# A change to a kernel

A Trainium2 kernel in raw Bass. Each change is traced through the code before it is run; then its result is given, and at the end why.

## The inputs

From the reference program:

~~~python
kernel_name = 'mk_vit_tower_cls_d4_tok_img1024_r4_e944b1'
~~~

The reference program's inputs, by name, type and shape:

~~~text
x: float32 [8, 256, 256, 1]
cls_tok: float32 [1, 1, 256]
L0_tok_Wa: float32 [1024, 1]
L0_tok_ba: float32 [1]
L0_tok_Wd1: float32 [3072, 3]
L0_tok_bd1: float32 [3]
L0_tok_Wd2: float32 [12288, 3]
L0_tok_bd2: float32 [3]
L0_tok_Wd3: float32 [49152, 3]
L0_tok_bd3: float32 [3]
L0_attn_Wk: float32 [64, 256]
L0_attn_Wv: float32 [64, 256]
L0_attn_Wq: float32 [64, 256]
L0_attn_Wg: float32 [1, 256]
L0_attn_bg: float32 [1]
L0_attn_Wo: float32 [256, 64]
L0_ffn_norm_scale: float32 [256]
L0_ffn_w_router: float32 [8, 256]
L0_ffn_w_up: float32 [8, 1024, 256]
L0_ffn_w_down: float32 [8, 256, 512]
L1_attn_Wq_down: float32 [256, 1024]
L1_attn_Wk_down: float32 [256, 1024]
L1_attn_Wv_down: float32 [256, 1024]
L1_attn_Wq_up_c: float32 [64, 8]
L1_attn_Wq_up_e: float32 [64, 8]
L1_attn_Wk_up_c: float32 [64, 8]
L1_attn_Wk_up_e: float32 [64, 8]
L1_attn_Wv_up: float32 [64, 16]
L1_attn_Wc: float32 [256, 256]
L1_ffn_w_router: float32 [16, 256]
L1_ffn_gate_up_proj: float32 [16, 256, 1024]
L1_ffn_down_proj: float32 [16, 512, 256]
L1_ffn_w_gate: float32 [512, 256]
L1_ffn_w_up: float32 [512, 256]
L1_ffn_w_down: float32 [256, 512]
L2_attn_Win_f: float32 [1024, 256]
L2_attn_convw_f: float32 [512, 4]
L2_attn_convb_f: float32 [512]
L2_attn_Wx_f: float32 [80, 512]
L2_attn_Wdt_f: float32 [512, 16]
L2_attn_bdt_f: float32 [512]
L2_attn_Alog_f: float32 [512, 32]
L2_attn_Dp_f: float32 [512]
L2_attn_Wout_f: float32 [256, 512]
L2_attn_ln_g_f: float32 [256]
L2_attn_ln_b_f: float32 [256]
L2_attn_Win_b: float32 [1024, 256]
L2_attn_convw_b: float32 [512, 4]
L2_attn_convb_b: float32 [512]
L2_attn_Wx_b: float32 [80, 512]
L2_attn_Wdt_b: float32 [512, 16]
L2_attn_bdt_b: float32 [512]
L2_attn_Alog_b: float32 [512, 32]
L2_attn_Dp_b: float32 [512]
L2_attn_Wout_b: float32 [256, 512]
L2_attn_ln_g_b: float32 [256]
L2_attn_ln_b_b: float32 [256]
L2_attn_Wfuse: float32 [256, 512]
L2_attn_bfuse: float32 [256]
L2_ffn_gate_w: float32 [8, 256]
L2_ffn_down_w: float32 [8, 64, 256]
L2_ffn_down_b: float32 [8, 64]
L2_ffn_up_w: float32 [8, 256, 64]
L2_ffn_up_b: float32 [8, 256]
L3_attn_W_Q: float32 [256, 256]
L3_attn_W_K: float32 [256, 256]
L3_attn_W_V: float32 [256, 256]
L3_attn_W_K_prime: float32 [256, 256]
L3_attn_W_O: float32 [256, 256]
L3_attn_alpha: float32 []
L3_ffn_router_w: float32 [32, 256]
L3_ffn_router_b: float32 [32]
L3_ffn_weights1: float32 [32, 256, 64]
L3_ffn_bias1: float32 [32, 64]
L3_ffn_weights2: float32 [32, 64, 256]
L3_ffn_bias2: float32 [32, 256]
~~~

## The kernel

This version passes the check below. Parts that the changes do not touch are left out, as marked.

~~~python
from contextlib import ExitStack
import numpy as np
import concourse.bass as bass
from concourse import mybir
F32 = mybir.dt.float32
BF16 = mybir.dt.bfloat16
U32 = mybir.dt.uint32
ALU = mybir.AluOpType
ACT = mybir.ActivationFunctionType
AX = mybir.AxisListType.X
P = 128
B = 8
# ... lines 13 to 19 left out
class Turn:
    def __init__(self, i, per, credit=0):
        self.i, self.per, self.credit = i, per, credit
    def __call__(self, n):
        return self.i * self.per + (n + self.credit)
def signal(nc, ctx, name):
    return ctx.enter_context(nc.semaphore(name))
class Link:
    def __init__(self, eng, sem):
        self.eng, self.sem, self.i, self.per, self.k, self.done = eng, sem, None, 0, 0, 0
    def __call__(self, ins):
        ins.then_inc(self.sem, 1)
        self.k += 1
        at = self.done + self.k
        self.eng.wait_ge(self.sem, at if self.i is None else self.i * self.per + at)
# ... lines 35 to 69 left out
def section_tokens(nc, k, img, wa, wd, tok_b):
    rows = [IMG >> l for l in range(4)]
    cols = [8 >> l for l in range(4)]
    BB = 2
    G = 32
    with ExitStack() as ctx:
        sb = lambda name, shape: ctx.enter_context(nc.sbuf_tensor("tok_" + name, shape, F32))
        pix = sb("pix", [P, BB, cols[0], rows[0]])
        lo = sb("lo", [P, BB, cols[1], rows[0]])
        hi = sb("hi", [P, BB, cols[1], rows[0]])
# ... lines 80 to 97 left out
        with nc.Block() as block:
            @block.sync
            def _(sp):
                sp.dma_start(pix[:], img).then_inc(img_in, 16)
                for g in range(4):
                    for l in (1, 2, 3):
                        sp.dma_start(w[l][G * g:G * g + G], wd[l]).then_inc(w_in, 16)
                    sp.dma_start(wca[G * g:G * g + G], wa).then_inc(w_in, 16)
                sp.dma_start(bias[:], tok_b.partition_broadcast(P)).then_inc(w_in, 16)
# ... lines 107 to 118 left out
            def _(act):
                act.wait_ge(logits, 1)
                nc.scalar.activation(ex[:], lg[:], ACT.Exp).then_inc(exped, 1)
            @block.vector
            def _(dve):
# ... lines 124 to 133 left out
                for l in (1, 2, 3):
                    R, N = cols[l], rows[l]
                    L, Hh = lo[:, :, 0:R, 0:2 * N], hi[:, :, 0:R, 0:2 * N]
# ... lines 137 to 149 left out
                dve.wait_ge(w_in, 16 * 17)
                for j, l in enumerate((3, 2, 1)):
                    n = 3 * cols[l] * rows[l]
                    for bb in range(BB):
                        for s in range(3):
                            at = j * 6 + bb * 3 + s
# ... lines 156 to 173 left out
                nc.vector.tensor_tensor(lg3, lg3, mx[:].unsqueeze(2).broadcast_to([P, 6, 3]), ALU.subtract).then_inc(logits, 1)
# ... lines 175 to 181 left out
                for bb in range(BB):
                    nc.vector.tensor_scalar_mul(low[3][:, bb], low[3][:, bb], ex[:, 18 + bb:19 + bb])
                    for j, l in enumerate((3, 2, 1)):
                        for s in range(3):
                            at = j * 6 + bb * 3 + s
                            last = nc.vector.tensor_scalar_mul(det[l][:, bb, s], det[l][:, bb, s], ex[:, at:at + 1])
                link(last)
                for l in (3, 2, 1):
                    R, N = cols[l], rows[l]
# ... lines 191 to 199 left out
                    for bb in range(BB):
                        L, Hh = lo[:, bb, 0:R, 0:2 * N], hi[:, bb, 0:R, 0:2 * N]
# ... lines 202 to 209 left out
def layer_norm(nc, k, block, after=None):
# ... lines 211 to 235 left out
    def scalar(act):
# ... lines 237 to 242 left out
        def root(i):
# ... lines 244 to 248 left out
            nc.scalar.activation(rstd[:], rstd[:], ACT.Exp, scale=-0.5).then_inc(k.ln_std, 1)
# ... lines 250 to 254 left out
    def vector(dve, use=None):
        def center(i):
            dve.wait_ge(k.ln_mean, i + 1)
            nc.vector.tensor_tensor(k.x[:, :, i, :], k.h[:, :, i, :], ps[:, 0, 0:T].unsqueeze(1).broadcast_to([P, C, T]), ALU.subtract).then_inc(k.ln_cent, 1)
        def normalize(i):
            dve.wait_ge(k.ln_std, i + 1)
            nc.vector.tensor_tensor(k.x[:, :, i, :], k.x[:, :, i, :], rstd[:].unsqueeze(1).broadcast_to([P, C, T]), ALU.mult).then_inc(k.ln_free, 1)
# ... lines 262 to 271 left out
def section_memory(nc, k, wqv, wk, wg, bg, wo):
# ... lines 273 to 276 left out
    with ExitStack() as ctx:
        sb = lambda name, shape: ctx.enter_context(nc.sbuf_tensor("mem_" + name, shape, F32))
# ... lines 279 to 295 left out
        with nc.Block() as block:
            @block.sync
            def _(sp):
                for dst, src in ((w_g[:], wg), (nbg[:], bg.partition_broadcast(P)), (w_qv[:], wqv), (w_k[:], wk), (w_o[:], wo)):
                    sp.dma_start(dst, src).then_inc(s["w_in"], 16)
# ... lines 301 to 310 left out
            def _(pe):
                def gate_row(i):
                    if i == 0:
                        pe.wait_ge(s["w_ready"], 1)
# ... lines 315 to 368 left out
                pe.wait_ge(s["w_in"], 16 * 5)
# ... lines 370 to 382 left out
            def _(act):
# ... lines 384 to 395 left out
                def decay(i):
                    act.wait_ge(s["cols"], i + 1)
                    nc.scalar.activation(dec[:, i % 2, :], dec[:, i % 2, :], ACT.Exp).then_inc(s["decays"], 1)
                def take_reads(i):
# ... lines 400 to 402 left out
                    nc.scalar.mul(reads[:], p_r[0:M, 0:T], SC).then_inc(s["reads_out"], 1)
                ln_scalar(act)
                act.wait_ge(s["w_ready"], 1)
                act.wait_ge(s["z_done"], 1)
                nc.scalar.activation(gate[:], p_z[0:B, 0:T], ACT.Exp, bias=nbg[0:B, :], scale=-1.0).then_inc(s["exp_gate"], 1)
# ... lines 408 to 419 left out
            def _(dve):
                link = Link(dve, k.dve_link)
                def columns(i):
                    dve.wait_ge(s["spread"], i + 1)
                    nc.vector.tensor_scalar(dec[:, i % 2, 0:T], p_c[:, 0:T], ccol[:, 0, i:i + 1], 0.0, ALU.subtract, ALU.min)
                    nc.vector.tensor_scalar(dec[:, i % 2, T:S3], p_c[:, P:T], ccol[:, 1, i:i + 1], 0.0, ALU.subtract, ALU.min).then_inc(s["cols"], 1)
# ... lines 426 to 438 left out
                dve.wait_ge(s["w_in"], 16 * 5)
                nc.vector.tensor_copy(w_gd[:, :, 0:B * B:B + 1], w_g[:].unsqueeze(2).broadcast_to([P, C, B]))
                nc.vector.tensor_scalar_mul(nbg[:], nbg[:], -1.0).then_inc(s["w_ready"], 1)
# ... lines 442 to 501 left out
def section_attention(nc, k, tag, causal, scale, con, w_q, w_k, w_v, w_o, fold=None, rope=None, w_k2=None, alpha=None):
# ... lines 503 to 506 left out
    with ExitStack() as ctx:
        sb = lambda name, shape, dt=F32: ctx.enter_context(nc.sbuf_tensor(tag + "_" + name, shape, dt))
# ... lines 509 to 524 left out
        maskb, eyeb = sb("maskb", [P, 2, 3 * P], BF16), sb("eyeb", [P, P], BF16)
# ... lines 526 to 553 left out
        with nc.Block() as block:
            @block.sync
            def _(sp):
                ld = lambda dst, src: sp.dma_start(dst, src).then_inc(s["w_in"], 16)
# ... lines 558 to 576 left out
            def _(pool):
                def last_token(i):
# ... lines 579 to 581 left out
                    nc.gpsimd.tensor_copy(xl[:, i % 2], k.x[:, :, i, T - 1:T].broadcast_to([P, C, HEADS])).then_inc(s["xl_in"], 1)
                def last_value(i):
# ... lines 584 to 586 left out
                    nc.gpsimd.tensor_tensor(vlb[:, i % 2, :, :, 0:DH], vr[:, i % 2].rearrange("p (g j d) -> p g j d", j=J4, d=DH),
                                            eye16.rearrange("p (g j) -> p g j", j=J4).unsqueeze(3).broadcast_to([HEADS, G, J4, DH]), ALU.mult).then_inc(s["vl_in"], 1)
# ... lines 589 to 613 left out
            def _(pe):
# ... lines 615 to 625 left out
                pe.wait_ge(s["w_in"], 16 * n_in)
# ... lines 627 to 661 left out
                def scores(u, a, jp):
# ... lines 663 to 677 left out
                    for t in range(2):
                        for o in range(2):
                            if row:
                                j = 2 * jp + o
                                r = slice(32 * j, 32 * j + 32)
                                at, w = (t * P, (t + 1) * P) if causal else (t * 256, 256)
                                ins1 = nc.tensor.matmul(dst1[:, o, at:at + w], q[r, b1, t * P:t * P + P], kk[r, b1, a, 0:w], start=not causal, stop=not causal or t == 1)
                        for o in range(2):
                            if col:
                                j = 2 * (1 - jp) + o
                                r = slice(32 * j, 32 * j + 32)
                                at, q0 = (t * 256, t * P) if causal else (t * 256, 0)
# ... lines 690 to 758 left out
                def last_out(i):
# ... lines 760 to 879 left out
            def _(dve):
# ... lines 881 to 887 left out
                for v in range(2):
                    nc.vector.tensor_copy(vlb[:, v, :, :, DH:32], eye16.rearrange("p (g j) -> p g j", j=J4).unsqueeze(3).broadcast_to([HEADS, G, J4, 32 - DH]))
                ins = nc.vector.tensor_copy(eyeb[:], k.ident[:])
                dve.wait_ge(s["w_in"], 16 * n_in)
# ... lines 892 to 922 left out
                def row_maxima(u, a, jp):
                    done(dve, "s1", u, a, jp)
                    src = bank("s1", u, a, jp)
                    js = slice(2 * jp, 2 * jp + 2)
                    if causal:
                        if u >= 2:
                            read_out(dve, "m", u - 2)
                        nc.vector.tensor_reduce(mp[:, u % 2, 0, js, MR], src[:, :, 0:P], AX, ALU.max)
                        ins = nc.vector.tensor_reduce(mp[:, u % 2, 1, js, MR], src[:, :, P:3 * P], AX, ALU.max)
                    else:
                        ins = nc.vector.tensor_reduce(mxr[:, a, js, :], src.rearrange("p o (t s) -> p o t s", t=2), AX, ALU.max)
# ... lines 934 to 983 left out
                def take_last_out(i):
                    done(dve, "lo", i)
                    released(nc.vector.tensor_tensor(lm[:, :, :, 0:DH], bank("lo", i)[0:HEADS, 0, 0:D].rearrange("p (g j d) -> p g j d", j=J4, d=DH),
                                                     eye16.rearrange("p (g j) -> p g j", j=J4).unsqueeze(3).broadcast_to([HEADS, G, J4, DH]), ALU.mult), "lo", i)
# ... lines 988 to 1019 left out
DI, NS_, RK, KC = 512, 32, 16, 4
DJ = DI // P
NQ_ = 8
QN = NS_ // NQ_
TU = T + KC - 1
def section_mamba(nc, k, con, dirs, bfuse):
    UN = 2 * B
    L = T - 1
    with ExitStack() as ctx:
        sb = lambda name, shape, dt=F32: ctx.enter_context(nc.sbuf_tensor("ssm_" + name, shape, dt))
        ps = lambda name, shape: ctx.enter_context(nc.psum_tensor("ssm_" + name, shape, F32))
        w_in, w_x = sb("win", [P, C, 2 * DI]), sb("wx", [P, DJ, 2 * NS_ + RK])
        w_dt = sb("wdt", [2 * NS_ + RK, DI])
        w_out, w_fu = sb("wout", [P, 2, DJ, D]), sb("wfu", [P, C, D])
        w_mid, skip = sb("wmid", [P, 2, DJ]), sb("skip", [P, 2, DJ, P])
        cols = sb("cols", [P, 2, DJ, KC + 3])
# ... lines 1036 to 1042 stand in the diff
        rank = sb("rank", [2 * NS_ + RK, T])
        cb = sb("cb", [P, NS_, L])
        eyeb = sb("eyeb", [3 * NS_, NS_], BF16)
        da = sb("da", [P, 2, NQ_, L])
        hs = sb("hs", [P, 2, NQ_, L])
        hc = sb("hc", [P, 2, NQ_, L])
        bc_l = sb("bcl", [P, 2, 2, NS_])
        h_l = sb("hl", [P, 2, DJ, NS_])
        da_l, t_l = sb("dal", [P, DJ, NS_]), sb("tl", [P, DJ, NS_])
        y_l = sb("yl", [P, 2, DJ])
        e1, e2 = sb("e1", [P, DJ, T]), sb("e2", [P, DJ, T])
# ... lines 1054 to 1068 stand in the diff
                body(2 * m + 1, 1, 0, 0, 0)
                body(2 * m + 2, 0, 0, 0, 0)
            body(B - 1, 1, 0, 0, 1)
            body(B, 0, 1, 0, 1)
            with eng.Fori(0, B // 2 - 1) as m:
                body(2 * m + (B + 1), 1, 1, 1, 1)
                body(2 * m + (B + 2), 0, 1, 1, 1)
            body(UN - 1, 1, 1, 1, None)
        def per_unit(eng, sem, u, per):
            n = [0]
            def link(ins):
                n[0] += 1
                assert n[0] <= per
                ins.then_inc(sem, 1)
                eng.wait_ge(sem, u * per + n[0])
            return link
        with nc.Block() as block:
            @block.sync
            def _(sp):
                f, b = dirs
# ... lines 1089 to 1096 stand in the diff
                for dst, src in ((w_in[:], b["win"]), (w_x[:], b["wx"]), (w_dt[2 * NS_:], b["wdt"])):
                    sp.dma_start(dst, src).then_inc(s["in_back"], 16)
                sp.wait_ge(s["f_done"], B)
                sp.dma_start(w_fu[:], b["wfu"]).then_inc(s["out_back"], 16)
            @block.gpsimd
            def _(pool):
                pool.wait_ge(k.ln_free, B + 1)
                pool.sem_inc(s["hc_done"], 4)
                def take(u, d):
                    dst = k.xb[:, :, 0:T] if d == 0 else k.xb[:, :, T - 1::-1]
                    nc.gpsimd.tensor_copy(dst, k.x[:, :, bass.ds(image(u, d), 1), :].rearrange("p c o t -> p c (o t)")).then_inc(s["x_in"], 1)
                def lead(v):
                    nc.gpsimd.memset(e2[:, :, 0:3], 0.0)
                    nc.gpsimd.memset(dt2[:, v, :, 0:2], 0.0)
                    nc.gpsimd.memset(dtu2[:, v, :, 0:1], 0.0).then_inc(s["lead"], 1)
                def taps(u, v, pair):
                    link = per_unit(pool, s["conv_link"], u * 2 + pair, KC - 1)
                    pool.wait_ge(s["proj_free"], Turn(u, 8, 2)(2 * pair + 2))
                    j = slice(2 * pair, 2 * pair + 2)
                    for src in (e2[:, j], dt2[:, v, j], dtu2[:, v, j]):
                        link(nc.gpsimd.tensor_tensor(e1[:, j], e1[:, j], src, ALU.add))
                def cut(u, m):
# ... lines 1119 to 1135 stand in the diff
                    link = per_unit(pool, s["last_link"], u, 4)
                    nc.gpsimd.tensor_tensor(y_l[:, 1, :], uc2[:, v, :, L], cols[:, d, :, KC + 2], ALU.mult)
                    over_j = lambda ap: ap.unsqueeze(1).broadcast_to([P, DJ, NS_])
                    link(nc.gpsimd.tensor_tensor(t_l[:], dtu2[:, v, :, L:T].broadcast_to([P, DJ, NS_]), over_j(bc_l[:, v, 0]), ALU.mult))
                    pool.wait_ge(s["decay_l"], u + 1)
                    settle(pool, k)
                    link(nc.gpsimd.tensor_tensor(h_l[:, v], h_l[:, v], da_l[:], ALU.mult))
                    link(nc.gpsimd.tensor_tensor(t_l[:], t_l[:], h_l[:, v], ALU.add))
                    nc.gpsimd.tensor_tensor(t_l[:], t_l[:], over_j(bc_l[:, v, 1]), ALU.mult).then_inc(s["sum_l"], 1)
                def last_gate(u, v):
                    pool.wait_ge(s["y_last"], u + 1)
                    settle(pool, k)
                    nc.gpsimd.tensor_tensor(y_l[:, 0, :], y_l[:, 0, :], y_l[:, 1, :], ALU.add).then_inc(s["last_link"], 1)
                    pool.wait_ge(s["last_link"], u * 4 + 4)
                    settle(pool, k)
                    nc.gpsimd.tensor_tensor(zs2[:, v, :, L], zs2[:, v, :, L], y_l[:, 0, :], ALU.mult).then_inc(s["z_last"], 1)
                def body(u, v, d, before, after):
                    scanned, summed, c_free = Turn(u, SUB, 4), Turn(u, NCH, 2), Turn(u, NS_, 2)
                    for n in range(NCH):
# ... lines 1155 to 1157 left out
                        for half in range(2):
                            part_ = slice(4 * half, 4 * half + 4)
# ... lines 1160 to 1162 left out
                            settle(pool, k)
                            if (n, half) == (4, 1) and before is not None:
                                last_gate(u - 1, 1 - v)
                            nc.gpsimd.tensor_copy(h_l[:, v, j, q * NQ_ + 4 * half:q * NQ_ + 4 * half + 4], hs[:, n % 2, part_, L - 1])
                            nc.gpsimd.tensor_tensor(hc[:, n % 2, part_], hs[:, n % 2, part_], cb[:, q * NQ_ + 4 * half:q * NQ_ + 4 * half + 4, :], ALU.mult).then_inc(s["hc_done"], 1)
                        if before is not None:
                            if n == 0:
                                last_rate(u - 1, 1 - v, before)
# ... lines 1171 to 1179 stand in the diff
                            if n == 2:
                                pool.wait_ge(s["dt_set"], Turn(u, DJ)(DJ))
                                settle(pool, k)
                                lead(1 - v)
                            if n in (5, 6):
                                taps(u + 1, 1 - v, n - 5)
# ... lines 1186 to 1202 stand in the diff
                last_gate(UN - 1, 1)
# ... lines 1204 to 1211 stand in the diff
                        ins = nc.tensor.matmul(pm[:, n % 2, 0:T], w_in[:, c, n * P:n * P + P], k.xb[:, c, 0:T], start=(c == 0), stop=(c == C - 1))
                    ins.then_inc(s["proj_done"], 1)
                def b_c_rank(u, v):
                    pe.wait_ge(s["proj_free"], Turn(u, 8, 2)(8))
                    pe.wait_ge(s["uc_done"], u + 1)
                    for j in range(DJ):
                        ins = nc.tensor.matmul(pm[0:2 * NS_ + RK, 0, 0:T], w_x[:, j, :], uc2[:, v, j, :], start=(j == 0), stop=(j == DJ - 1))
                    ins.then_inc(s["xd_done"], 1)
                def time_step(u, j):
                    if j == 0:
                        pe.wait_ge(s["xd_out"], u + 1)
                    r = slice(2 * NS_, 2 * NS_ + RK)
                    if j >= 2:
                        pe.wait_ge(s["dt_free"], Turn(u, DJ)(j if j == 3 else 1))
# ... lines 1226 to 1232 stand in the diff
                        ins = nc.tensor.matmul(pm[:, 0, m * NS_:m * NS_ + NS_], src[:, v, L:T].broadcast_to([3 * NS_, P]), eyeb[:], start=True, stop=True)
                    ins.then_inc(s["last_bc"], 1)
                def spread_b(u, v, p):
# ... lines 1236 to 1242 stand in the diff
                    if m % 2 == 0:
                        pe.wait_ge(s["hc_done"], Turn(u, 2 * NCH, 4)(2 * n + m // 2 + 1))
                    if m == 0 and q == 0:
                        pe.wait_ge(s["ys_done"], Turn(u, DJ, 2)(j - 1))
                    if m == 0 and q == 0:
                        nc.tensor.matmul(py[:, j % 2, 0:L], skip[:, d, j, :], uc2[:, v, j, 0:L], start=True, stop=False)
                    for o in range(2):
                        st = 2 * m + o
                        ins = nc.tensor.matmul(py[:, j % 2, 0:L], k.ident[:], hc[:, n % 2, st, :], start=False, stop=(q == QN - 1 and st == NQ_ - 1))
                    if m == 3:
                        ins.then_inc(s["y_free"], 1)
                def outward(u, v, d, m):
                    if m == 0:
                        pe.wait_ge(s["ys_done"], Turn(u, DJ, 2)(DJ))
                        pe.wait_ge(s["z_last"], u + 1)
                    c = m // 2
                    for j in (2 * (m % 2), 2 * (m % 2) + 1):
                        ins = nc.tensor.matmul(pm[:, c, 0:T], w_out[:, d, j, c * P:c * P + P], zs2[:, v, j, :], start=(j == 0), stop=(j == DJ - 1))
                    if m == 3:
                        ins.then_inc(s["o_done"], 1)
                def variance(u):
                    pe.wait_ge(s["sqd"], u + 1)
                    for c in range(C):
                        ins = nc.tensor.matmul(pm[:, 1, 0:T], k.mean[:], k.ln_sq[:, c, :], start=(c == 0), stop=(c == C - 1))
                    ins.then_inc(s["var"], 1)
                def fuse(u, c):
                    pe.wait_ge(s["normed"], u + 1)
                    for cc in range(C):
                        ins = nc.tensor.matmul(pm[:, c, 0:T], w_fu[:, cc, c * P:c * P + P], k.ln_cen[:, cc, :], start=(cc == 0), stop=(cc == C - 1))
                    if c == 0:
                        ins.then_inc(s["f_done"], 1)
                def body(u, v, d, before, after):
                    if before is not None:
                        pe.wait_ge(s["f_out"], u + 1)
                    pe.wait_ge(s["dt_free"], Turn(u, DJ)(DJ))
                    pe.wait_ge(s["last_out"], u + 1)
                    for n in range(NCH):
                        for m in range(4):
# ... lines 1281 to 1291 left out
                            if after is not None:
                                if (n, m) == (4, 0):
                                    if (after, d) == (1, 0):
                                        pe.wait_ge(s["in_back"], 16 * 3)
                                    pe.wait_ge(s["x_in"], u + 2)
                                    pe.wait_ge(s["c_free"], Turn(u, NS_, 2)(NS_))
# ... lines 1298 to 1311 left out
                                if (n, m) == (14, 2):
                                    if before is not None:
                                        pe.wait_ge(s["f_out"], u + 2)
                                    spread_last(u + 1, 1 - v)
                            if before is not None:
                                if n == 6:
                                    if m == 0:
                                        if after is not None:
                                            pe.wait_ge(s["proj_free"], Turn(u + 1, 8, 2)(DJ))
                                        else:
                                            pe.wait_ge(s["c_free"], Turn(u, NS_, 2)(NS_))
                                    outward(u - 1, 1 - v, before, m)
                                if (n, m) == (11, 1):
                                    if after is not None:
                                        pe.wait_ge(s["dt_free"], Turn(u + 1, DJ)(2))
                                    variance(u - 1)
                                if (n, m) == (12, 2):
                                    fuse(u - 1, 1)
                                if (n, m) == (13, 0):
                                    if after is not None:
                                        pe.wait_ge(s["dt_free"], Turn(u + 1, DJ)(DJ))
                                    fuse(u - 1, 0)
                    if (before, d) == (0, 1):
                        pe.wait_ge(s["out_back"], 16)
# ... lines 1336 to 1344 stand in the diff
                pe.wait_ge(s["w_ready"], 2)
                units(pe, body)
                last = UN - 1
                for n in (NCH - 2, NCH - 1):
                    for m in range(4):
                        total(last, 1, 1, n, m)
                pe.wait_ge(s["f_out"], last + 2)
                for m in range(4):
                    outward(last, 1, 1, m)
                variance(last)
                fuse(last, 1)
                fuse(last, 0)
            @block.scalar
# ... lines 1358 to 1367 stand in the diff
                    if n == 0:
                        act.wait_ge(s["lead"], u + 1)
                    act.wait_ge(s["proj_done"], Turn(u, 8)(n + 1))
                    for m, dst in enumerate((e2[:, n, 3:T], dt2[:, v, n, 2:T], dtu2[:, v, n, 1:T])):
                        nc.scalar.activation(dst, pm[:, n % 2, 0:T - (KC - 1 - m)], ACT.Copy, scale=cols[:, d, n, m:m + 1])
                    nc.scalar.activation(e1[:, n, :], pm[:, n % 2, 0:T], ACT.Identity, bias=cols[:, d, n, KC:KC + 1], scale=cols[:, d, n, KC - 1:KC]).then_inc(s["proj_free"], 1)
                def take_z(u, v):
                    for n in range(DJ):
                        act.wait_ge(s["proj_done"], Turn(u, 8)(DJ + n + 1))
                        nc.scalar.activation(zs2[:, v, n, :], pm[:, n % 2, 0:T], ACT.Silu).then_inc(s["proj_free"], 1)
                    act.wait_ge(s["conv_link"], Turn(u, 2 * (KC - 1))(2 * (KC - 1)))
                    nc.scalar.activation(uc2[:, v], e1[:], ACT.Silu).then_inc(s["uc_done"], 1)
                    act.preload_act_table_set("natural_log_exp_and_others")
                def take_rank(u):
                    act.wait_ge(s["xd_done"], u + 1)
                    nc.scalar.copy(rank[:], pm[0:2 * NS_ + RK, 0, 0:T]).then_inc(s["xd_out"], 1)
                    act.wait_ge(s["xd_out"], u + 1)
                    nc.scalar.copy(part[:, 0, :], rank[0:2 * NS_, :]).then_inc(s["part_set"], 1)
                def second(u):
                    act.wait_ge(s["part_cut"], 2 * u + 1)
                    nc.scalar.copy(part[:, 1, :], rank[0:2 * NS_, :]).then_inc(s["part_set"], 1)
                def stack(u, v):
                    act.wait_ge(s["part_cut"], 2 * u + 2)
                    for m, src in enumerate((part[:, 0], part[:, 1], rank)):
                        at = slice(m * NS_, m * NS_ + NS_)
                        nc.scalar.copy(bst2[at, v, :], src[0:NS_, :])
                        ins = nc.scalar.copy(cst2[at, v, :], src[NS_:2 * NS_, :])
                    ins.then_inc(s["stacked"], 1)
                def take_dt(u, v, d, j):
                    act.wait_ge(s["dt_done"], Turn(u, DJ)(j + 1))
                    src = pm[:, int(j == 1), 0:T]
                    nc.scalar.activation(dt2[:, v, j, :], src, ACT.Relu, bias=cols[:, d, j, KC + 1:KC + 2])
                    nc.scalar.activation(e1[:, j, :], src, ACT.Abs, bias=cols[:, d, j, KC + 1:KC + 2]).then_inc(s["dt_free"], 1)
                def soften(u, v):
                    hlink = per_unit(act, s["act_head"], u, 2)
                    act.wait_ge(s["dt_free"], Turn(u, DJ)(DJ))
                    hlink(nc.scalar.activation(e1[:], e1[:], ACT.Exp, scale=-1.0))
# ... lines 1405 to 1410 stand in the diff
                def square(u):
                    act.wait_ge(s["o_out"], u + 1)
                    nc.scalar.activation(k.ln_sq[:], k.ln_cen[:], ACT.Square).then_inc(s["sqd"], 1)
                def root(u):
                    act.wait_ge(s["var"], u + 1)
                    per_unit(act, s["act_tail"], u, 1)(nc.scalar.activation(k.ln_rstd[:], pm[:, 1, 0:T], ACT.Ln, bias=k.eps[:, 0:1]))
                    nc.scalar.activation(pm[:, 1, 0:T], k.ln_rstd[:], ACT.Exp, scale=-0.5).then_inc(s["std"], 1)
                def affine(u, d):
                    act.wait_ge(s["scaled"], u + 1)
                    for c in range(C):
                        ins = nc.scalar.activation(k.ln_cen[:, c, :], k.ln_cen[:, c, :], ACT.Identity, bias=lnc[:, d, 1, c:c + 1], scale=lnc[:, d, 0, c:c + 1])
                    ins.then_inc(s["normed"], 1)
                def decay(u, v, d, n, m, free):
                    j, q = n // QN, n % QN
                    if q == 0 and m == 0:
                        act.wait_ge(s["dt_set"], Turn(u, DJ)(j + 1))
                    if free is not None:
                        act.wait_ge(s["b_free"], free)
                    for o in range(2):
                        st = q * NQ_ + 2 * m + o
                        ins = nc.scalar.activation(da[:, n % 2, 2 * m + o, 1:L], dt2[:, v, j, 1:L], ACT.Exp, scale=a_n[:, d, j, st:st + 1])
                    ins.then_inc(s["da_done"], 1)
                def take_last(u, v):
                    act.wait_ge(s["last_bc"], u + 1)
                    nc.scalar.copy(bc_l[:, v], pm[:, 0, 0:2 * NS_].rearrange("p (m n) -> p m n", m=2)).then_inc(s["last_out"], 1)
                def decay_last(u):
                    act.wait_ge(s["rate_l"], u + 1)
                    nc.scalar.activation(da_l[:], da_l[:], ACT.Exp).then_inc(s["decay_l"], 1)
                def body(u, v, d, before, after):
                    for n in range(NCH):
# ... lines 1441 to 1450 left out
                        for m in range(4):
                            free = Turn(u, SUB, 4)(4 * (n - 1) + m + 1) if n or before is not None else None
# ... lines 1453 to 1456 left out
                            if n < QN:
                                for o in range(2):
                                    st = NQ_ * n + 2 * m + o
                                    act.wait_ge(s["c_done"], Turn(u, NS_)(st + 1))
                                    nc.scalar.copy(cb[:, st, :], pm[:, st % 2, 0:L]).then_inc(s["c_free"], 1)
                        if n == 1 and before is not None:
                            decay_last(u - 1)
                        if after is not None:
# ... lines 1465 to 1474 left out
                                take_dt(u + 1, 1 - v, after, 0)
                                take_dt(u + 1, 1 - v, after, 1)
                                second(u + 1)
                            if n == 11:
                                take_dt(u + 1, 1 - v, after, 2)
                            if n == 12:
                                take_dt(u + 1, 1 - v, after, 3)
                                soften(u + 1, 1 - v)
# ... lines 1483 to 1499 stand in the diff
                last = UN - 1
                decay_last(last)
                take_out(last)
                square(last)
                root(last)
                affine(last, 1)
            @block.vector
            def _(dve):
                ln_vector(dve)
# ... lines 1509 to 1518 stand in the diff
                for dd in range(2):
                    for j in range(DJ):
                        ins = nc.vector.tensor_scalar(skip[:, dd, j, :], k.ident[:], cols[:, dd, j, KC + 2:KC + 3], None, ALU.mult)
                ins.then_inc(s["w_ready"], 1)
                dve.sem_inc(s["b_free"], 4)
                dve.sem_inc(s["y_free"], 2)
                dve.sem_inc(s["ys_done"], 2)
                dve.sem_inc(s["f_out"], 2)
                def out_chunk(u, v, d, j):
                    dve.wait_ge(s["y_free"], Turn(u, NCH, 2)((j + 1) * QN))
                    nc.vector.tensor_tensor(zs2[:, v, j, 0:L], zs2[:, v, j, 0:L], py[:, j % 2, 0:L], ALU.mult).then_inc(s["ys_done"], 1)
                def out_last(u):
                    dve.wait_ge(s["sum_l"], u + 1)
                    nc.vector.tensor_reduce(y_l[:, 0, :], t_l[:], AX, ALU.add).then_inc(s["y_last"], 1)
                def scale(u):
                    dve.wait_ge(s["std"], u + 1)
                    nc.vector.tensor_tensor(k.ln_cen[:], k.ln_cen[:], pm[:, 1, 0:T].unsqueeze(1).broadcast_to([P, C, T]), ALU.mult).then_inc(s["scaled"], 1)
                def add(u, d):
                    dve.wait_ge(s["f_done"], u + 1)
                    for c in range(C):
                        hb = k.h[:, c, bass.ds(image(u, d), 1), :].rearrange("p o t -> p (o t)")
                        if d == 0:
                            ins = nc.vector.scalar_tensor_tensor(out=hb, in0=pm[:, c, 0:T], scalar=lnc[:, 0, 2, c:c + 1], in1=hb, op0=ALU.add, op1=ALU.add)
                        else:
                            ins = nc.vector.tensor_tensor(hb, hb, pm[:, c, T - 1::-1], ALU.add)
                    ins.then_inc(s["f_out"], 1)
                def product(u, v, p):
                    j = p // (4 * QN)
                    if p % (4 * QN) == 0:
                        dve.wait_ge(s["dt_set"], Turn(u, DJ)(j + 1))
                    b2 = pb[:, p % 4]
                    dve.wait_ge(s["b_done"], Turn(u, SUB)(p + 1))
                    nc.vector.tensor_tensor(b2, b2, dtu2[:, v, j:j + 1, 0:L].broadcast_to([P, 2, L]), ALU.mult).then_inc(s["b_set"], 1)
                def body(u, v, d, before, after):
                    for n in range(NCH):
                        q = n % QN
                        j = n // QN
                        for m in range(4):
# ... lines 1557 to 1561 left out
                            if m % 2 == 0:
                                dve.wait_ge(s["hc_done"], Turn(u, 2 * NCH, 4)(2 * n + m // 2 - 3))
                            dve.wait_ge(s["da_done"], Turn(u, SUB)(p + 1))
                            dve.wait_ge(s["b_set"], Turn(u, SUB)(p + 1))
                            two = lambda ap: ap.rearrange("p s t -> p (s t)")
                            nc.vector.tensor_tensor_scan(two(hs[:, n % 2, 2 * m:2 * m + 2, :]), two(da[:, n % 2, 2 * m:2 * m + 2, :]), two(pb[:, p % 4]), 0.0, ALU.mult, ALU.add).then_inc(s["b_free"], 1)
# ... lines 1568 to 1586 left out
def section_adapters(nc, k, w_g, w_d, b_d, w_u, b_u):
    E, BN = 8, 64
    HC = E * BN // P
    with ExitStack() as ctx:
        sb = lambda name, shape, dt=F32: ctx.enter_context(nc.sbuf_tensor("ada_" + name, shape, dt))
# ... lines 1592 to 1597 left out
        st = sb("st", [B, 4])
# ... lines 1599 to 1606 left out
        py = k.ln_ps
        s = {n: signal(nc, ctx, "ada_" + n) for n in "w_in pooled logits sm_in sm_out diag_set spread gates_set h_done h_act h_scaled y_done y_out".split()}
        ln_tensor, ln_scalar, ln_vector = layer_norm(nc, k, None)
        with nc.Block() as block:
            @block.sync
            def _(sp):
                for dst, src in ((wg[:], w_g), (wd[:], w_d), (wu[:], w_u), (bd[:], b_d), (bu[:], b_u), (iota[:], k.iota[0:E].partition_broadcast(P))):
                    sp.dma_start(dst, src).then_inc(s["w_in"], 16)
            @block.tensor
            def _(pe):
# ... lines 1617 to 1633 left out
                pe.wait_ge(s["w_in"], 16 * 6)
# ... lines 1635 to 1648 left out
            def _(act):
                ln_scalar(act)
                act.wait_ge(s["sm_in"], 1)
                nc.scalar.activation(ex[:], lg[:], ACT.Exp).then_inc(s["sm_out"], 1)
                act.wait_ge(s["w_in"], 16 * 6)
# ... lines 1654 to 1663 left out
            def _(dve):
# ... lines 1665 to 1669 left out
                def scale(i):
                    dve.wait_ge(s["h_act"], 2 * i + 2)
                    g = gcol[:, i, :].unsqueeze(2).broadcast_to([P, HC, T])
# ... lines 1673 to 1682 left out
                link(nc.vector.tensor_reduce(st[:, 0:1], pl[0:B, 0:E], AX, ALU.max))
                nc.vector.tensor_scalar(lg[:], pl[0:B, 0:E], st[:, 0:1], None, ALU.subtract).then_inc(s["sm_in"], 1)
                dve.wait_ge(s["w_in"], 16 * 6)
                dve.wait_ge(s["sm_out"], 1)
                link(nc.vector.tensor_reduce(st[:, 1:2], ex[:], AX, ALU.add))
                link(nc.vector.reciprocal(st[:, 1:2], st[:, 1:2]))
                link(nc.vector.tensor_scalar(ex[:], ex[:], st[:, 1:2], None, ALU.mult))
                link(nc.vector.max(mx[:], ex[:]))
                link(nc.vector.max_index(ix[:], mx[:], ex[:]))
                link(nc.vector.tensor_tensor(st[:, 2:3], mx[:, 0:1], mx[:, 1:2], ALU.add))
# ... lines 1693 to 1700 left out
                nc.vector.tensor_tensor(diag[:], wt[:].unsqueeze(1).broadcast_to([B, B, E]), k.ident[0:B, 0:B].unsqueeze(2).broadcast_to([B, B, E]), ALU.mult).then_inc(s["diag_set"], 1)
# ... lines 1702 to 1718 left out
NCK = -(-NTOK // P)
# ... lines 1720 to 1722 left out
NCK = -(-NTOK // P)
def chunk_width(m):
    return min(P, NTOK - m * P)
def section_sparse(nc, k, tag, E, top, w_router, w_up, w_down, b_router=None, scale=None, shared=False):
# ... lines 1727 to 1735 left out
    with ExitStack() as ctx:
        sb = lambda name, shape, dt=F32: ctx.enter_context(nc.sbuf_tensor(tag + "_" + name, shape, dt))
# ... lines 1738 to 1748 left out
        mx, st, gt = sb("mx", [P, 2, NCK]), sb("st", [P, NCK]), sb("gt", [P, 3, NCK])
# ... lines 1750 to 1799 left out
        with nc.Block() as block:
            @block.sync
            def _(sp):
# ... lines 1803 to 1813 left out
                sp.dma_start(x_dram.rearrange("(r p) d -> p r d", p=P), zero[:].unsqueeze(1).broadcast_to([P, NBLK, D])).then_inc(s["zeroed"], 16)
# ... lines 1815 to 1862 left out
            def _(pe):
# ... lines 1864 to 1869 left out
                def variance(i):
                    pe.wait_ge(s["sqd"], i + 1)
# ... lines 1872 to 1875 left out
                    ins.then_inc(s["var"], 1)
                def turn_and_route(i):
                    if i == 0:
                        pe.wait_ge(s["rw_set"], 1)
                    for m in chunks_of[i]:
                        w = chunk_width(m)
                        at = slice(m * P, m * P + w)
# ... lines 1883 to 2002 left out
            def _(act):
                act.preload_act_table_set("natural_log_exp_and_others")
                def square(i):
                    act.wait_ge(s["cent"], i + 1)
                    if i >= 2:
                        act.wait_ge(s["var"], i - 1)
                    nc.scalar.activation(sq[i % 2][:], k.x[:, :, i, :], ACT.Square).then_inc(s["sqd"], 1)
                def root(i):
                    act.wait_ge(s["var"], i + 1)
# ... lines 2012 to 2017 left out
                    nc.scalar.activation(rstd[:, i % 2], rstd[:, i % 2], ACT.Exp, scale=-0.5).then_inc(s["std"], 1)
# ... lines 2019 to 2032 left out
                if glu:
                    act.wait_ge(s["gate_in"], 1)
                    nc.scalar.activation(gt[:, 2, :], gt[:, 2, :], ACT.Exp).then_inc(s["exp_in"], 1)
# ... lines 2036 to 2055 left out
                def activate(b):
# ... lines 2057 to 2061 left out
                    else:
# ... lines 2063 to 2065 left out
                        nc.scalar.activation(ht[0:64, b % 2, :], pu[0:64, b % 2, 0, 0:P], ACT.Relu, bias=wt[0:64, b % WR, 128 + D:129 + D]).then_inc(s["hid_in"], 1)
                def take_result(b):
# ... lines 2068 to 2070 left out
                    nc.scalar.activation(yo[:, b % YR, :], pl[:, 1, 0:D], ACT.Copy if glu else ACT.Relu).then_inc(s["y_in"], 1)
# ... lines 2072 to 2083 left out
            def _(dve):
# ... lines 2085 to 2105 left out
                def center(i):
                    dve.wait_ge(s["mean"], i + 1)
                    nc.vector.tensor_tensor(k.x[:, :, i, :], k.h[:, :, i, :], pu[:, i % 2, 0, 0:T].unsqueeze(1).broadcast_to([P, C, T]), ALU.subtract).then_inc(s["cent"], 1)
                def normalize(i):
                    dve.wait_ge(s["std"], i + 1)
# ... lines 2111 to 2142 left out
                if K == 2:
                    nc.vector.tensor_tensor(gt[:, 2, :], mx[:, 1, :], mx[:, 0, :], ALU.subtract).then_inc(s["gate_in"], 1)
# ... lines 2145 to 2241 left out
        sb = lambda name, shape, dt=F32: ctx.enter_context(nc.sbuf_tensor(name, shape, dt))
# ... lines 2243 to 2323 left out
def layouts(i):
# ... lines 2325 to 2374 left out
    a["sel"] = np.tile(np.eye(NS_, dtype=np.float32), (3, 1))
# ... lines 2376 to 2402 left out
~~~

## The check

Each version is built for the chip and then run in the instruction-level simulator with its race detector on. The run must end, and the outputs must be finite and agree with the reference within bounds. A version can fail by a data race, a semaphore race, a deadlock, NaN or inf, wrong values, a read of memory that it has not written, or a refusal by the build. The simulator fills memory that was never written with NaN and refuses most reads of bytes that still belong to an earlier tile.

## Change 1, to the kernel above

~~~diff
--- before.py
+++ after.py
@@ -1036,7 +1036,6 @@
         a_n = sb("an", [P, 2, DJ, NS_])
         lnc = sb("lnc", [P, 2, 3, C])
         eye3 = sb("eye3", [3 * NS_, NS_])
-        sel = sb("sel", [3 * NS_, NS_, P], BF16)
         uc2, zs2, dt2, dtu2 = (sb(n, [P, 2, DJ, T]) for n in ("uc", "zs", "dt", "dtu"))
         part = sb("part", [2 * NS_, 2, T], BF16)
         bst2, cst2 = sb("bst", [3 * NS_, 2, T], BF16), sb("cst", [3 * NS_, 2, T], BF16)
@@ -1054,15 +1053,17 @@
         pb = ps("pb", [P, 4, 2, L])
         py = ps("py", [P, 2, BANK])
         pm = k.ln_ps
-        names = ("w_in w_ready sel_set rates in_back out_back x_in proj_done proj_free lead uc_done xd_done xd_out part_set part_cut stacked last_bc last_out rate_l decay_l sum_l y_last z_last dt_done "
+        names = ("w_first w_in w_ready eye_set rates in_back out_back x_in proj_done proj_free lead uc_done xd_done xd_out part_set part_cut stacked last_bc last_out rate_l decay_l sum_l y_last z_last dt_done "
                  "dt_free dt_exp dt_set c_done c_free b_done b_free da_done b_set hc_done y_free ys_done o_done o_out "
-                 "sqd var std scaled normed f_done f_out conv_link soft_link last_link act_head act_tail").split()
+                 "sqd var std scaled normed f_done f_out conv_link soft_link soft_low soft_top last_link act_head act_tail").split()
         s = {n: signal(nc, ctx, "ssm_" + n) for n in names}
         ln_tensor, ln_scalar, ln_vector = layer_norm(nc, k, None)
         NCH = DJ * QN
         SUB = 4 * NCH
         def image(u, d):
             return u - B * d
+        def one_state(n):
+            return eyeb[:, n:n + 1].broadcast_to([3 * NS_, P])
         def units(eng, body):
             body(0, 0, 0, None, 0)
             with eng.Fori(0, B // 2 - 1) as m:
@@ -1089,8 +1090,8 @@
                 first = ((w_in[:], f["win"]), (cols[:, 0], f["cols"]), (w_x[:], f["wx"]), (w_dt[2 * NS_:], f["wdt"]), (a_n[:, 0], f["alog"]),
                          (a_n[:, 1], b["alog"]), (cols[:, 1], b["cols"]), (w_out[:, 0], f["wout"]), (w_out[:, 1], b["wout"]), (w_fu[:], f["wfu"]), (lnc[:, 0, 0:2], f["ln"]),
                          (lnc[:, 1, 0:2], b["ln"]), (lnc[:, 0, 2], bfuse), (eye3[:], con["sel"]))
-                for dst, src in first:
-                    sp.dma_start(dst, src).then_inc(s["w_in"], 16)
+                for n, (dst, src) in enumerate(first):
+                    sp.dma_start(dst, src).then_inc(s["w_first" if n < 2 else "w_in"], 16)
                 sp.wait_ge(s["proj_done"], 8 * B)
                 sp.wait_ge(s["xd_done"], B)
                 sp.wait_ge(s["dt_done"], DJ * B)
@@ -1119,17 +1120,28 @@
                     pool.wait_ge(s["part_set"], 2 * u + m + 1)
                     r = slice(0, 2 * NS_)
                     nc.gpsimd.tensor_tensor(rank[r, :], rank[r, :], part[:, m, :], ALU.subtract).then_inc(s["part_cut"], 1)
-                def soften(u, v, j):
-                    link = per_unit(pool, s["soft_link"], u * DJ + j, 5)
-                    if j == 0:
+                def cut_low(u, v, lo, hi):
+                    w, js = hi - lo, slice(lo, hi)
+                    link = soft_link(u, lo)
+                    if lo == 0:
                         pool.wait_ge(s["dt_exp"], u + 1)
-                    link(nc.gpsimd.tensor_tensor(e1[:, j, :], e1[:, j, :], dtu2[:, v, j, :], ALU.mult))
-                    link(nc.gpsimd.tensor_tensor(e1[:, j, :], e1[:, j, :], e2[:, j, :], ALU.subtract))
+                    link(nc.gpsimd.tensor_tensor(e1[:, js], e1[:, js], dtu2[:, v, js], ALU.mult), w)
+                    nc.gpsimd.tensor_tensor(e1[:, js], e1[:, js], e2[:, js], ALU.subtract).then_inc(s["soft_low"], w)
+                def soften(u, v, lo, hi):
+                    w, js = hi - lo, slice(lo, hi)
+                    link = soft_link(u, DJ + 2 * lo)
+                    pool.wait_ge(s["soft_top"], Turn(u, DJ)(hi))
                     settle(pool, k)
-                    link(nc.gpsimd.tensor_scalar_max(e1[:, j, :], e1[:, j, :], 0.0))
-                    link(nc.gpsimd.tensor_tensor(e1[:, j, :], e1[:, j, :], e2[:, j, :], ALU.add))
-                    link(nc.gpsimd.tensor_tensor(dt2[:, v, j, :], dt2[:, v, j, :], e1[:, j, :], ALU.add))
-                    nc.gpsimd.tensor_tensor(dtu2[:, v, j, :], dt2[:, v, j, :], uc2[:, v, j, :], ALU.mult).then_inc(s["dt_set"], 1)
+                    link(nc.gpsimd.tensor_tensor(e1[:, js], e1[:, js], e2[:, js], ALU.add), w)
+                    link(nc.gpsimd.tensor_tensor(dt2[:, v, js], dt2[:, v, js], e1[:, js], ALU.add), w)
+                    nc.gpsimd.tensor_tensor(dtu2[:, v, js], dt2[:, v, js], uc2[:, v, js], ALU.mult).then_inc(s["dt_set"], w)
+                def soft_link(u, at):
+                    n = [at]
+                    def link(ins, w):
+                        n[0] += w
+                        ins.then_inc(s["soft_link"], w)
+                        pool.wait_ge(s["soft_link"], u * 3 * DJ + n[0])
+                    return link
                 def last_rate(u, v, d):
                     nc.gpsimd.tensor_tensor(da_l[:], a_n[:, d], dt2[:, v, :, L:T].broadcast_to([P, DJ, NS_]), ALU.mult).then_inc(s["rate_l"], 1)
                 def last_token(u, v, d):
@@ -1171,9 +1183,7 @@
                             if n == 2:
                                 last_token(u - 1, 1 - v, before)
                         if n == 0:
-                            soften(u, v, 2)
-                        if n == 2:
-                            soften(u, v, 3)
+                            soften(u, v, 2, 4)
                         if after is not None:
                             if n == 1:
                                 take(u + 1, after)
@@ -1186,17 +1196,19 @@
                             if n in (9, 10):
                                 cut(u + 1, n - 9)
                             if n == 12:
-                                soften(u + 1, 1 - v, 0)
-                            if n == 14:
-                                soften(u + 1, 1 - v, 1)
+                                cut_low(u + 1, 1 - v, 0, 4)
+                            if n == 13:
+                                soften(u + 1, 1 - v, 0, 2)
                 take(0, 0)
                 lead(0)
                 for pair in range(2):
                     taps(0, 0, pair)
                 for m in range(2):
                     cut(0, m)
-                for j in range(2):
-                    soften(0, 0, j)
+                cut_low(0, 0, 0, 1)
+                soften(0, 0, 0, 1)
+                cut_low(0, 0, 1, 4)
+                soften(0, 0, 1, 2)
                 units(pool, body)
                 last_rate(UN - 1, 1, 1)
                 last_token(UN - 1, 1, 1)
@@ -1204,8 +1216,7 @@
             @block.tensor
             def _(pe):
                 ln_tensor(pe)
-                pe.wait_ge(s["sel_set"], 1)
-                pe.wait_ge(s["w_in"], 16 * 14)
+                pe.wait_ge(s["w_first"], 16 * 2)
                 def project(u, n):
                     pe.wait_ge(s["proj_free"], Turn(u, 8, 2)(n - 1))
                     for c in range(C):
@@ -1226,7 +1237,7 @@
                     nc.tensor.matmul(pm[:, int(j == 1), 0:T], w_dt[r, j * P:j * P + P], rank[r, :], start=True, stop=True).then_inc(s["dt_done"], 1)
                 def spread_c(u, v, n):
                     pe.wait_ge(s["c_free"], Turn(u, NS_, 2)(n - 1))
-                    nc.tensor.matmul(pm[:, n % 2, 0:L], sel[:, n, :], cst2[:, v, 0:L], start=True, stop=True).then_inc(s["c_done"], 1)
+                    nc.tensor.matmul(pm[:, n % 2, 0:L], one_state(n), cst2[:, v, 0:L], start=True, stop=True).then_inc(s["c_done"], 1)
                 def spread_last(u, v):
                     pe.wait_ge(s["stacked"], u + 1)
                     for m, src in enumerate((bst2, cst2)):
@@ -1236,7 +1247,7 @@
                     pe.wait_ge(s["b_free"], Turn(u, SUB, 4)(p - 3))
                     for o in range(2):
                         st = 2 * (p % (NS_ // 2)) + o
-                        ins = nc.tensor.matmul(pb[:, p % 4, o, :], sel[:, st, :], bst2[:, v, 0:L], start=True, stop=True)
+                        ins = nc.tensor.matmul(pb[:, p % 4, o, :], one_state(st), bst2[:, v, 0:L], start=True, stop=True)
                     ins.then_inc(s["b_done"], 1)
                 def total(u, v, d, n, m):
                     j, q = n // QN, n % QN
@@ -1336,9 +1347,11 @@
                 pe.wait_ge(s["x_in"], 1)
                 for n in range(8):
                     project(0, n)
+                pe.wait_ge(s["w_in"], 16 * 12)
                 b_c_rank(0, 0)
                 for j in range(DJ):
                     time_step(0, j)
+                pe.wait_ge(s["eye_set"], 1)
                 spread_last(0, 0)
                 for p in range(2):
                     spread_b(0, 0, p)
@@ -1358,10 +1371,7 @@
             def _(act):
                 ln_scalar(act)
                 link = Link(act, k.act_link)
-                act.wait_ge(s["w_in"], 16 * 14)
-                act.wait_ge(s["rates"], 1)
-                link(nc.scalar.activation(a_n[:], a_n[:], ACT.Exp))
-                link(nc.scalar.mul(a_n[:], a_n[:], -1.0))
+                act.wait_ge(s["w_first"], 16 * 2)
                 act.sem_inc(s["proj_free"], 2)
                 act.sem_inc(s["c_free"], 2)
                 def take_u(u, v, d, n):
@@ -1405,6 +1415,9 @@
                     nc.scalar.activation(dtu2[:, v], e1[:], ACT.Identity, bias=k.ones[:, 0:1], scale=-0.5)
                     hlink(nc.scalar.activation(e2[:], e1[:], ACT.Ln, bias=k.ones[:, 0:1]))
                     act.sem_inc(s["dt_exp"], 1)
+                def soft_top(u, lo, hi):
+                    act.wait_ge(s["soft_low"], Turn(u, DJ)(hi))
+                    nc.scalar.activation(e1[:, lo:hi], e1[:, lo:hi], ACT.Relu).then_inc(s["soft_top"], hi - lo)
                 def take_out(u):
                     act.wait_ge(s["o_done"], u + 1)
                     nc.scalar.copy(k.ln_cen[:], pm[:, :, 0:T]).then_inc(s["o_out"], 1)
@@ -1483,17 +1496,25 @@
                             if n == 13:
                                 stack(u + 1, 1 - v)
                             if n == 14:
+                                soft_top(u + 1, 0, 4)
                                 take_last(u + 1, 1 - v)
                 for n in range(DJ):
                     take_u(0, 0, 0, n)
                 take_z(0, 0)
+                act.wait_ge(s["rates"], 1)
+                link(nc.scalar.activation(a_n[:], a_n[:], ACT.Exp))
+                nc.scalar.mul(a_n[:], a_n[:], -1.0).then_inc(s["rates"], 1)
                 take_rank(0)
+                act.wait_ge(s["w_in"], 16 * 12)
                 for j in range(DJ):
                     take_dt(0, 0, 0, j)
                 second(0)
                 soften(0, 0)
+                soft_top(0, 0, 1)
                 stack(0, 0)
+                soft_top(0, 1, 4)
                 take_last(0, 0)
+                act.wait_ge(s["rates"], 2)
                 for m in range(4):
                     decay(0, 0, 0, 0, m, None)
                 units(act, body)
@@ -1509,10 +1530,10 @@
                 dve.wait_ge(k.ln_free, B + 1)
                 link = Link(dve, k.dve_link)
                 link(nc.vector.memset(da[:, :, :, 0:1], 0.0))
-                dve.wait_ge(s["w_in"], 16 * 14)
+                dve.wait_ge(s["w_first"], 16 * 2)
+                dve.wait_ge(s["w_in"], 16 * 12)
                 nc.vector.tensor_scalar_min(a_n[:], a_n[:], 83.0).then_inc(s["rates"], 1)
-                nc.vector.tensor_copy(eyeb[:], eye3[:])
-                nc.vector.tensor_copy(sel[:], eye3[:].unsqueeze(2).broadcast_to([3 * NS_, NS_, P])).then_inc(s["sel_set"], 1)
+                nc.vector.tensor_copy(eyeb[:], eye3[:]).then_inc(s["eye_set"], 1)
                 link(nc.vector.tensor_reduce(w_mid[:], w_out[:], AX, ALU.add))
                 link(nc.vector.tensor_scalar_mul(w_mid[:], w_mid[:], 1.0 / D))
                 nc.vector.tensor_tensor(w_out[:], w_out[:], w_mid[:].unsqueeze(3).broadcast_to([P, 2, DJ, D]), ALU.subtract).then_inc(s["w_ready"], 1)
~~~

### Trace

1. The hunks, in order.
- `sel` [96, 32, 128] bf16 is removed.
- Semaphores: `w_first`, `soft_low`, `soft_top` added, `sel_set` becomes `eye_set`; `one_state(n)` is column n of `eyeb` broadcast to [96, 128].
- SP: the first two DMAs (`w_in`, `cols[:, 0]`) count on `w_first`, the other twelve on `w_in`.
- Pool: `soften` is split into `cut_low` and `soften` over ranges of j; the max with 0 leaves Pool; new `soft_link` counting.
- Pool body: `soften(u, v, 2, 4)` at n == 0, `cut_low(u+1, 0, 4)` at n == 12, `soften(u+1, 0, 2)` at n == 13; new prologue.
- PE: opening wait is `w_first` 32; `spread_c` and `spread_b` use `one_state`; later waits on `w_in` 192 and `eye_set`.
- ACT: `a_n` Exp and mul move after `take_z`; new `soft_top` (Relu on `e1`), called at n == 14 and twice in the prologue.
- DVE: waits `w_first` 32 and `w_in` 192; the `eyeb` copy signals `eye_set`.

2. DMA counts. `first` has 14 entries: 2 × 16 = 32 on `w_first`, 12 × 16 = 192 on `w_in`. Every wait names the full total. `project` reads `w_in` behind `w_first`; `take_u` reads `cols[:, 0]` behind `w_first`; `b_c_rank` and `time_step` read `w_x`, `w_dt` behind 192. `cols[:, 1]` is read by ACT and Pool only in later units, after `act.wait_ge(s["w_in"], 16 * 12)` and the chains that follow. Counts and readers match.

3. `rates`. DVE's min raises it to 1, ACT waits 1, runs Exp through `link`, then the mul raises it to 2, and ACT waits 2 before `decay`. The second increment is issued only after ACT's own wait for 1. Pool's `last_rate` reads `a_n` from u = 1, behind scans that follow `decay`. Closed by `act.wait_ge(s["rates"], 2)`.

4. `one_state`. `eyeb` is written by the DVE copy, and PE waits `eye_set` before `spread_last`, which precedes every `spread_b` and `spread_c`. The stationary operand is bf16 in SBUF, [96, 128], free step 0; its values equal the old `sel[:, n, :]`. Is a step of 0 buildable? `spread_last` builds `src[:, v, L:T].broadcast_to([3 * NS_, P])`, the same shape, dtype and step in the same operand position, so the form is demonstrated to build.

5. `soft_link`, 3 · DJ = 12 per unit. Unit 0: `cut_low(0,0,0,1)` adds 1, waits 1. `soften(0,0,0,1)` starts at `at` = 4 + 0, so it adds 1 (value 2) and waits 0 + 5. Is that reachable? Pool's increments so far: 1 from `cut_low`, 1 from the first link of `soften`. `cut_low(0,0,1,4)`, which would add 3, comes after `soften(0,0,0,1)` in Pool's program:
`cut_low(0, 0, 0, 1)`, `soften(0, 0, 0, 1)`, `cut_low(0, 0, 1, 4)`, `soften(0, 0, 1, 2)`.
In `link`: `n[0] += w` gives 4 + 1 = 5, then `pool.wait_ge(s["soft_link"], u * 3 * DJ + n[0])` waits for 5. The semaphore holds 2. The only incrementing line printed is `ins.then_inc(s["soft_link"], w)` inside Pool's own `link`, and the old users of `soft_link` are removed by the diff. The numbering `DJ + 2 * lo` assumes all four `cut_low` counts come before any `soften` count, which holds in the loop but not in the prologue.

6. Does Pool reach that wait? `taps` needs `proj_free`, supplied by `take_u`. `cut(0,0)` needs `part_set` 1 from `take_rank`; `cut(0,1)` needs 2 from `second(0)`, which waits `part_cut` 1. ACT's `soften` raises `dt_exp` to 1. `cut_low(0,0,0,1)` links at 0 + 1 = 1, met, and raises `soft_low` to 1. ACT `soft_top(0,0,1)` waits `Turn(0,4)(1)` = 1, runs Relu, raises `soft_top` to 1. Pool's `soften` waits `soft_top` 1, passes, settles, issues the add, and then waits `soft_link` ≥ 5 with the value at 2. It stays there on every schedule.

7. The rest of the machine behind that stall. ACT runs `stack(0, 0)`, then `soft_top(0, 1, 4)` waits `soft_low` 4, which holds 1. `dt_set` is never raised, so DVE's `product` and ACT's `decay` cannot start. PE runs `spread_last` and two `spread_b` and stops in its body. No engine can add to `soft_link`.

8. Any fault before the stall? Accesses up to that point: `cut_low` reads `dtu2`, `e2`, `e1` after `dt_exp`, raised after the `hlink` on the Ln. The Relu on `e1[:, 0:1]` follows `soft_low`, and Pool's add follows `soft_top`. `stack` reads `part` and `rank` behind `part_cut` 2. `spread_last` writes `pm[:, 0]` behind `stacked`, which follows ACT's `dt_free` wait in `soften`. The wider increments (`w` of 2, 3, 4) on compute instructions are a build question: the Trainium skill, "Trainium Kernel Development and Optimization", says compute semaphores step by 1, while the printed lines show no builder check either way. This is a possible refusal, not an established one. SBUF shrinks by 32 × 128 × 2 = 8192 bytes a partition. Net three more semaphores; the total cannot be formed.

9. The steady loop, briefly. For unit u+1, `cut_low(0,4)` waits 12(u+1) + 4, `soften(0,2)` waits +6 and +8, `soften(2,4)` starts at 8 and waits +10, +12: consistent. Pool's `soften(u+1, 0, 2)` at n == 13 waits `soft_top`, which ACT gives at n == 14. ACT's `decay` at n == 14 waits `b_free` from scans of n = 13, which wait `hc_done` credit count 2·13 + 1 − 3 + 4 = 28 of the unit, i.e. 24 real increments, Pool's n = 11. No evident cycle; some ACT waits in that body are left out. This part is never reached.

10. Weighing. The certain fault is the prologue's `soft_link` wait: 5 required, 2 present, and the missing 3 are issued later by the same blocked engine. It does not depend on timing. A build refusal of multi-count increments ranks below as merely possible, and no race was found ahead of the stall. The forecast is that the run hangs in the Mamba section's prologue, with Pool stuck in `soften(0, 0, 0, 1)`.

Verdict before the run: it deadlocks (chance of passing: 2 in 100).

### Result

The version deadlocked.

~~~text
DeadlockException: Deadlock detected!
simulate(): machine quiescent with 8 timeline(s) still parked — deadlock:
  Core 0: PL waits for an instruction of its own.
  The program has branches, so an instruction said to be still to come may never run.
  Core 0: PL is stuck at I-11704 (TensorTensor, kernel.py:1136): ssm_soft_link (Sem164) is 2 and must be >= 5. PL I-11704 (TensorTensor, kernel.py:1136) would add 1, but PL is stuck at it; 40 more instructions would add to it.
  Core 0: SP is stuck at I-11664 (EventSemaphore, just before kernel.py:1099): ssm_proj_done (Sem130) is 8 and must be >= 64. PE I-14331 (Matmult, kernel.py:1223) would add 1, but comes 89 instructions after I-14187, where PE is stuck; 55 more instructions would add to it.
  Core 0: PE is stuck at I-14187 (EventSemaphore, just before kernel.py:1250): ssm_last_out (Sem193) is 0 and must be >= 1. ACT I-19231 (TensorCopy, kernel.py:1448) would add 1, but comes 2 instructions after I-19228, where ACT is stuck; 7 more instructions would add to it.
  Core 0: ACT is stuck at I-19228 (EventSemaphore, just before kernel.py:1420): ssm_soft_low (Sem163) is 1 and must be >= 4. PL I-11709 (TensorTensor, kernel.py:1129) would add 3, but comes 4 instructions after I-11704, where PL is stuck; 7 more instructions would add to it.
  Core 0: DVE is stuck at I-22931 (EventSemaphore, just before kernel.py:1572): ssm_dt_set (Sem184) is 0 and must be >= 1. PL I-11706 (TensorTensor, kernel.py:1137) would add 1, but comes 1 inst
~~~

## Trying a fix

Step 5 found this: `ssm_soft_link` is 2, Pool needs 5, and the 3 from line 1129 come after its stall. A repair can number links in issue order. The prologue's second `cut_low` has the same slip: it starts at 1 instead of 3.

~~~diff
--- before.py
+++ after.py
@@ -1123,12 +1123,12 @@
                 def cut_low(u, v, lo, hi):
                     w, js = hi - lo, slice(lo, hi)
-                    link = soft_link(u, lo)
+                    link = soft_link(u, 3 * lo)
                     if lo == 0:
                         pool.wait_ge(s["dt_exp"], u + 1)
                     link(nc.gpsimd.tensor_tensor(e1[:, js], e1[:, js], dtu2[:, v, js], ALU.mult), w)
                     nc.gpsimd.tensor_tensor(e1[:, js], e1[:, js], e2[:, js], ALU.subtract).then_inc(s["soft_low"], w)
-                def soften(u, v, lo, hi):
+                def soften(u, v, lo, hi, low=DJ):
                     w, js = hi - lo, slice(lo, hi)
-                    link = soft_link(u, DJ + 2 * lo)
+                    link = soft_link(u, low + 2 * lo)
                     pool.wait_ge(s["soft_top"], Turn(u, DJ)(hi))
                     settle(pool, k)
@@ -1207,5 +1207,5 @@
                     cut(0, m)
                 cut_low(0, 0, 0, 1)
-                soften(0, 0, 0, 1)
+                soften(0, 0, 0, 1, 1)
                 cut_low(0, 0, 1, 4)
                 soften(0, 0, 1, 2)
~~~

Unit 0 now waits for 1; 2 and 3; 6; 7 and 8; then 10 and 12 in the body, each equal to the increments issued. Later units keep 4, 6, 8, 10 and 12. No space or semaphore is added. The run built with increments above 1, so that doubt is gone. The remaining risk is the steady loop, hidden so far: a cycle or race around the new `soft_top` hand-over and the left-out lines. Chance of passing: 85 in 100.

The patched version passed the check.

The run confirms the recounted starts in the prologue and shows no second fault in the loop; the patched version was not run on a chip. The patch cures the fault: each wait names the total that Pool has issued by then, and the split ranges and `soft_top` hand-over stay. Nothing is given up. `3 * lo` still fits only calls where every j below `lo` is already cut and softened, as printed here. No hunk was tested alone. The 3 that `soft_link` lacked come from line 1128, not from line 1129 as the try says: line 1129 adds 3 to `soft_low`. Behind the patched `soften`, the second `cut_low` with its old start would wait for 4 with 3 already there, so it would neither hang nor pass before its own 3 landed.

## Why change 1 failed

The rule comes from the code: a wait on a semaphore that only the waiting engine raises must not exceed the running total it has issued, because a higher count can be supplied only by instructions behind the wait. To show that the latest increment has landed, the wait must exceed the total without it.

Before the change, `per_unit(pool, s["soft_link"], u * DJ + j, 5)` gave each j five counts, and prologue and loop both took j in order, so numbering and issue order agreed.

A chip would hang too (not run): the Trainium skill, "Debugging Trainium Hangs", names unsatisfiable semaphore waits as a cause of hangs.

The trace in hindsight. Step 5 decided it, and step 7's stalls on ACT, DVE and PE match the message.

Doubts settled: `one_state` and the multi-count increments of step 8 built, and the patched version keeps both. The increments disagree with the Trainium skill, "Trainium Kernel Development and Optimization", which has compute semaphores step by 1; they were not run on a chip. Step 9 rested in part on left-out ACT lines; the patched version keeps the same loop counts and ends in the simulator.

To carry over. When a self-wait count is derived from an index formula and a prologue calls the same helpers in a different order from the loop, add up the increments in issue order for the prologue and the loop separately and compare each wait with the running total.
